# A change to a kernel

A Trainium2 kernel in raw Bass. Each change is traced through the code before it is run; then its result is given, and at the end why.

## The inputs

From the reference program:

~~~python
kernel_name = 'mk_xattn_seq_d4_seqx_r4_6c9fbd'
~~~

The reference program's inputs, by name, type and shape:

~~~text
x: float32 [16, 128, 512]
ctx_2048: float32 [16, 128, 512]
mask_1x1xSxS2_fc1: float32 [1, 1, 128, 128]
mask_Bx1xSxS2_ff1: float32 [16, 1, 128, 128]
mask_Bx1xSxS2_ff0: float32 [16, 1, 128, 128]
mask_BxS2_ik0: int32 [16, 128]
L0_xattn_ln1_s: float32 [512]
L0_xattn_ln1_b: float32 [512]
L0_xattn_w_qkv: float32 [512, 1536]
L0_xattn_b_qkv: float32 [1536]
L0_xattn_w_ao: float32 [512, 512]
L0_xattn_b_ao: float32 [512]
L0_xattn_ln2_s: float32 [512]
L0_xattn_ln2_b: float32 [512]
L0_xattn_w_q: float32 [512, 512]
L0_xattn_b_q: float32 [512]
L0_xattn_w_kv: float32 [512, 1024]
L0_xattn_b_kv: float32 [1024]
L0_xattn_w_co: float32 [512, 512]
L0_xattn_b_co: float32 [512]
L0_xattn_ln3_s: float32 [512]
L0_xattn_ln3_b: float32 [512]
L0_xattn_w1: float32 [512, 2048]
L0_xattn_b1: float32 [2048]
L0_xattn_w2: float32 [2048, 512]
L0_xattn_b2: float32 [512]
L1_xattn_Wq: float32 [512, 512]
L1_xattn_bq: float32 [512]
L1_xattn_Wk: float32 [512, 128]
L1_xattn_bk: float32 [128]
L1_xattn_Wv: float32 [512, 128]
L1_xattn_bv: float32 [128]
L1_xattn_Wo: float32 [512, 512]
L1_xattn_bo: float32 [512]
L1_xattn_gamma: float32 [512]
L1_xattn_beta: float32 [512]
L2_xattn_ln1_w: float32 [512]
L2_xattn_ln1_b: float32 [512]
L2_xattn_ln2_w: float32 [512]
L2_xattn_ln2_b: float32 [512]
L2_xattn_maa_x: float32 [512]
L2_xattn_maa_w1: float32 [512, 160]
L2_xattn_maa_w2: float32 [5, 32, 512]
L2_xattn_maa_stack: float32 [1, 5, 512]
L2_xattn_time_decay: float32 [512]
L2_xattn_td_w1: float32 [512, 64]
L2_xattn_td_w2: float32 [64, 512]
L2_xattn_u: float32 [32, 16, 1]
L2_xattn_Wr: float32 [512, 512]
L2_xattn_Wk: float32 [512, 512]
L2_xattn_Wv: float32 [512, 512]
L2_xattn_Wg: float32 [512, 512]
L2_xattn_Wo: float32 [512, 512]
L2_xattn_gn_w: float32 [512]
L2_xattn_gn_b: float32 [512]
L2_xattn_ffn_maa_k: float32 [512]
L2_xattn_ffn_maa_r: float32 [512]
L2_xattn_Wfk: float32 [512, 512]
L2_xattn_Wfr: float32 [512, 512]
L2_xattn_Wfv: float32 [512, 512]
L3_xattn_q_w: float32 [512, 512]
L3_xattn_q_b: float32 [512]
L3_xattn_kv_w: float32 [512, 1024]
L3_xattn_kv_b: float32 [1024]
L3_xattn_out_w: float32 [512, 512]
L3_xattn_out_b: float32 [512]
L3_xattn_postnorm_w: float32 [512]
L3_xattn_mlp_w1: float32 [512, 2048]
L3_xattn_mlp_b1: float32 [2048]
L3_xattn_mlp_w2: float32 [2048, 512]
L3_xattn_mlp_b2: float32 [512]
~~~

## The kernel

This version passes the check below. Parts that the changes do not touch are left out, as marked.

~~~python
from contextlib import ExitStack
import numpy as np
import concourse.bass as bass
from concourse import mybir
F32 = mybir.dt.float32
I32 = mybir.dt.int32
ALU = mybir.AluOpType
ACT = mybir.ActivationFunctionType
AX = mybir.AxisListType
B = 16
T = 128
D = 512
C = D // 128
SL = 2
NIT = B // SL
TT = SL * T
# ... lines 17 to 33 left out
def wait_count(engine, sem, count):
    if not isinstance(count, int) or count > 0:
        engine.wait_ge(sem, count)
# ... lines 37 to 39 left out
        self.banks, self.items = banks, {item: n for n, item in enumerate(items)}
# ... lines 41 to 45 left out
    def bank(self, item):
        return self.banks[self.index(item)]
# ... lines 48 to 65 left out
        for bank, uses in need.items():
# ... lines 67 to 69 left out
        self.banks, self.where, self.count = banks, {}, {}
# ... lines 71 to 86 left out
        for b, item, ahead in body:
# ... lines 88 to 91 left out
    def bank(self, item):
        return self.banks[self.where[item]]
# ... lines 94 to 109 left out
def is_first(it):
    return isinstance(it, int) and it == 0
# ... lines 112 to 139 left out
def row_stats(nc, dve, rows, stats, touched, sems, it, eps, mean_square=False):
# ... lines 141 to 148 left out
    if mean_square:
        nc.vector.tensor_tensor(stats[:, :, 8:9], stats[:, :, 6:7], stats[:, :, 6:7], ALU.mult).then_inc(var_done, 1)
        dve.wait_ge(var_done, it * 2 + 1)
        nc.vector.scalar_tensor_tensor(stats[:, :, 9:10], stats[:, :, 8:9], eps, stats[:, :, 7:8],
                                       ALU.add, ALU.add).then_inc(var_done, 1)
    else:
        nc.vector.tensor_scalar(stats[:, :, 9:10], stats[:, :, 7:8], eps, None, ALU.add).then_inc(var_done, 2)
# ... lines 156 to 159 left out
class FirstRows:
# ... lines 161 to 164 left out
        self.rstd = sb("first_rstd", [128, SL, 1])
# ... lines 166 to 172 left out
    def scale(self, pool, at, minus_half):
        if at and at[1] is not None:
            rstd_on_pool(self.nc, pool, self.stats, self.rstd, minus_half, self.norm_sems[2], self.rstd_done, at[1])
    def normalise(self, dve, at):
        if not at or at[1] is None:
            return
        _, n, eps, rms = at
        for k in range(SL):
            dve.wait_ge(self.loaded[k], 16 * at[0] + 16)
        row_stats(self.nc, dve, [self.x[:, k, :] for k in range(SL)], self.stats, self.touched, self.norm_sems, n, eps,
                  mean_square=rms)
        dve.wait_ge(self.rstd_done, n + 1)
        for k in range(SL):
            rows = self.x[:, k, :]
            if rms:
                self.nc.vector.tensor_scalar(rows, rows, self.rstd[:, k, :], None, ALU.mult).then_inc(self.xn_done, 1)
            else:
                self.nc.vector.tensor_scalar(rows, rows, self.stats[:, k, 6:7], self.rstd[:, k, :],
                                             ALU.subtract, ALU.mult).then_inc(self.xn_done, 1)
# ... lines 192 to 196 left out
def attention_phase(nc, cfg, const, x_in, x_out, ctx_t, mask, value_bias, weights, own_weights, next_weights):
# ... lines 198 to 200 left out
    NK = 2 * T if latent else T
# ... lines 202 to 225 left out
    with ExitStack() as stack:
        def sb(name, shape, dt=F32):
            return stack.enter_context(nc.sbuf_tensor(f"{kind}_{name}", shape, dt))
        def ps(name, shape):
            return stack.enter_context(nc.psum_tensor(f"{kind}_{name}", shape, F32))
        sem = Semaphores(nc, kind, stack)
# ... lines 232 to 236 left out
        rstd = sb("rstd", [128, SL, 1])
# ... lines 238 to 290 left out
        stored = [sem(f"stored{k}") for k in range(SL)]
# ... lines 292 to 310 left out
        def _(sp):
# ... lines 312 to 345 left out
            def load_residual(it, k):
                seq = sequences(sp, it)
                if not is_first(it):
                    if grouped:
                        sp.wait_ge(y_done, it * 2 - 1 + k)
                    else:
                        sp.wait_ge(stored[k], it * 16)
                sp.dma_start(xres[:, k, :], x_in[seq[k]]).then_inc(xres_loaded[k], 16)
            def store(it, k):
# ... lines 355 to 359 left out
                sp.dma_start(x_out[seq[k]], o[:, k, :]).then_inc(stored[k], 16)
# ... lines 361 to 385 left out
            for k in range(SL):
                sp.wait_ge(stored[k], 16)
# ... lines 388 to 391 left out
            for k in range(SL):
                sp.wait_ge(stored[k], 16 * NIT)
        @block.gpsimd
        def _(pool):
            def norm_scale(it):
                rstd_on_pool(nc, pool, stats, rstd, minus_half, norm_sems[2], rstd_done, it - 1 if normed else it)
            def add_bias(it, u, part):
# ... lines 399 to 401 left out
                nc.gpsimd.tensor_tensor(half, half,
                                        bias[:, u, :].unsqueeze(1).unsqueeze(1).to_broadcast([128, 4, 2, T]),
                                        ALU.add).then_inc(bias_added, 1)
            def residual_bias(it, k):
                pool.wait_ge(xres_loaded[k], it * 16 + 16)
                nc.gpsimd.tensor_tensor(xres[:, k, :], xres[:, k, :], row(cfg["bo"]), ALU.add).then_inc(xres_done, 1)
# ... lines 408 to 547 left out
        def _(dve):
# ... lines 549 to 554 left out
            def norm_stats(it):
                for k in range(SL):
                    dve.wait_ge(x_loaded[k], it * 16)
                row_stats(nc, dve, [x[:, k, :] for k in range(SL)], stats, touched, norm_sems, it - 1, cfg["eps"])
# ... lines 559 to 584 left out
            def output_norm(it):
                dve.wait_ge(rstd_done, it + 1)
                for k in range(SL):
                    wait_count(dve, stored[k], it * 16)
# ... lines 589 to 621 left out
            def scale_and_mask(it, u):
# ... lines 623 to 625 left out
                if latent:
# ... lines 627 to 629 left out
                    nc.vector.scalar_tensor_tensor(out, src, scale, bcast(bias[:, k, :], [128, 8, NK], 1),
                                                   ALU.mult, ALU.add).then_inc(scores_read, 1)
# ... lines 632 to 657 left out
            def normalise(it, k):
                dve.wait_ge(pj.full_sem(("ri", k)), pj.uses_with(it, ("ri", k)))
                nc.vector.tensor_copy(ri[:, :], pj.bank(("ri", k))[:, :]).then_inc(pj.free_sem(("ri", k)), 1)
                dve.wait_ge(pj.free_sem(("ri", k)), pj.uses_with(it, ("ri", k)))
                dve.wait_ge(pj.full_sem(("pv", k)), pj.uses_with(it, ("pv", k)))
                nc.vector.tensor_tensor(o_t[:, k, :, :].rearrange("p c t -> p (c t)"), pj.bank(("pv", k))[:, :],
                                        ri[:, :], ALU.mult).then_inc(pj.free_sem(("pv", k)), 1)
# ... lines 665 to 770 left out
        def _(pe):
# ... lines 772 to 842 left out
            def scores(it, u):
# ... lines 844 to 847 left out
                if grouped:
                    for i in range(2):
                        for r in range(4):
                            product = nc.tensor.matmul(sc[:, r, i * 256:(i + 1) * 256],
                                                       q_t[32 * r:32 * r + 32, 2 * (u % 2) + i, k * T:k * T + T],
                                                       k_pair[32 * r:32 * r + 32, k, :, :], start=True, stop=True)
                else:
                    for i in range(4 // KB):
                        for r in range(4):
                            m = i + (4 // KB) * (u % UPS)
                            product = nc.tensor.matmul(sc[:, r, i * NK:(i + 1) * NK],
# ... lines 859 to 861 left out
                product.then_inc(scores_ready, 1)
# ... lines 863 to 1102 left out
def group_phase(nc, cfg, const, x_in, x_out, ctx_t, mask, value_bias, weights, own_weights, next_weights):
    kind = cfg["kind"]
    NK, NH = T, 32
# ... lines 1106 to 1120 left out
    with ExitStack() as stack:
        def sb(name, shape, dt=F32):
            return stack.enter_context(nc.sbuf_tensor(f"{kind}_{name}", shape, dt))
        def ps(name, shape):
            return stack.enter_context(nc.psum_tensor(f"{kind}_{name}", shape, F32))
        sem = Semaphores(nc, kind, stack)
# ... lines 1127 to 1130 left out
        rstd = sb("rstd", [128, SL, 1])
# ... lines 1132 to 1165 left out
        stored = [sem(f"stored{k}") for k in range(SL)]
# ... lines 1167 to 1183 left out
        def _(sp):
# ... lines 1185 to 1206 left out
            def store(it, k):
                seq = sequences(sp, it)
                sp.wait_ge(y_done, it * 2 + k + 1)
                sp.dma_start(x_out[seq[k]], o[:, k, :]).then_inc(stored[k], 16)
# ... lines 1211 to 1232 left out
            for k in range(SL):
                sp.wait_ge(stored[k], 16)
# ... lines 1235 to 1237 left out
            for k in range(SL):
                sp.wait_ge(stored[k], 16 * NIT)
        @block.gpsimd
        def _(pool):
# ... lines 1242 to 1245 left out
            def scale_output(it, k):
# ... lines 1247 to 1249 left out
                nc.gpsimd.tensor_tensor(o[:, k, :], o[:, k, :], row("g_beta"), ALU.add).then_inc(y_done, 1)
            def residual_bias(it, k):
                pool.wait_ge(xres_loaded[k], it * 16 + 16)
                nc.gpsimd.tensor_tensor(xres[:, k, :], xres[:, k, :], row(cfg["bo"]), ALU.add).then_inc(xres_done, 1)
# ... lines 1254 to 1338 left out
        def _(dve):
# ... lines 1340 to 1357 left out
            def output_norm(it, k):
                dve.wait_ge(rstd_done, it * 2 + k + 1)
                wait_count(dve, stored[k], it * 16)
# ... lines 1361 to 1371 left out
            def scale_and_mask(it, u):
# ... lines 1373 to 1375 left out
                nc.vector.scalar_tensor_tensor(S[:, u, :, :], sc[:, :, :].rearrange("p r (i t) -> p (r i) t", i=4),
                                               scale, bcast(msk[:, k, :], [128, 16, T], 1),
                                               ALU.mult, ALU.add).then_inc(scores_read, 1)
# ... lines 1379 to 1395 left out
            def normalise(it, k):
                dve.wait_ge(pj.free_sem(("ri", k)), pj.uses_with(it, ("ri", k)))
                dve.wait_ge(pj.full_sem(("pv", k)), pj.uses_with(it, ("pv", k)))
                nc.vector.tensor_tensor(o_t[:, k, :, :].rearrange("p c t -> p (c t)"), pj.bank(("pv", k))[:, :],
                                        ri[:, :], ALU.mult).then_inc(pj.free_sem(("pv", k)), 1)
# ... lines 1401 to 1405 left out
            def body(it):
# ... lines 1407 to 1410 left out
                else:
                    normalise(it - 1, 1)
# ... lines 1413 to 1430 left out
                normalise(it, 0)
# ... lines 1432 to 1467 left out
            normalise(NIT - 1, 1)
            first.normalise(dve, following)
# ... lines 1470 to 1473 left out
        def _(pe):
# ... lines 1475 to 1525 left out
            def scores(it, u):
# ... lines 1527 to 1530 left out
                for i in range(2):
                    for r in range(4):
                        product = nc.tensor.matmul(sc[:, r, i * 256:(i + 1) * 256],
                                                   q_t[32 * r:32 * r + 32, 2 * (u % 2) + i, k * T:k * T + T],
                                                   k_pair[32 * r:32 * r + 32, k, :, :], start=True, stop=True)
                product.then_inc(scores_ready, 1)
# ... lines 1537 to 1650 left out
def mlp_phase(nc, cfg, const, x_in, x_out, x_res, weights, own_weights, next_weights):
# ... lines 1652 to 1655 left out
    with ExitStack() as stack:
        def sb(n, shape):
            return stack.enter_context(nc.sbuf_tensor(f"{name}_{n}", shape, F32))
        sem = Semaphores(nc, name, stack)
        x = sb("x", [128, SL, D])
        xr = sb("x_res", [128, SL, D]) if rms else x
# ... lines 1662 to 1665 left out
        rstd = sb("rstd", [128, SL, 1])
# ... lines 1667 to 1669 left out
        banks = [stack.enter_context(nc.psum_tensor(f"{name}_bank{i}", [128, BANK], F32)) for i in range(8)]
# ... lines 1671 to 1676 left out
        stored = sem("stored")
# ... lines 1678 to 1682 left out
        def _(sp):
            def load(it, after=None):
                seq = sequences(sp, it)
                for k in range(SL):
# ... lines 1687 to 1690 left out
                    if rms:
                        sp.dma_start(xr[:, k, :], x_res[seq[k]]).then_inc(r_loaded[k], 16)
            def store(it):
                seq = sequences(sp, it)
                for k in range(SL):
                    sp.wait_ge(po.free_sem(("out", k)), po.uses_with(it, ("out", k)))
                    sp.dma_start(x_out[seq[k]], y[:, k, :]).then_inc(stored, 16)
# ... lines 1698 to 1703 left out
            if following:
                sp.wait_ge(stored, 16 * SL * (NIT - 1))
                first.load(sp, following, x_out)
            store(NIT - 1)
            sp.wait_ge(stored, 16 * B)
        @block.gpsimd
        def _(pool):
            def norm_scale(it):
                rstd_on_pool(nc, pool, stats, rstd, minus_half, norm_sems[2], rstd_done, it - 1)
            def body(it, last=False):
                for k in range(SL):
                    pool.wait_ge((r_loaded if rms else x_loaded)[k], it * 16 + 16)
                    if not isinstance(it, int) or it > 0:
                        pool.wait_ge(po.free_sem(("out", k)), po.uses_with(it - 1, ("out", k)))
                    nc.gpsimd.tensor_tensor(xres[:, k, :], xr[:, k, :], row(cfg["b2"]), ALU.add)\
# ... lines 1719 to 1747 left out
        def _(dve):
            def normalise(it):
                for k in range(SL):
                    dve.wait_ge(x_loaded[k], it * 16 + 16)
                row_stats(nc, dve, [x[:, k, :] for k in range(SL)], stats, touched, norm_sems, it - 1, cfg["eps"],
                          mean_square=rms)
                dve.wait_ge(rstd_done, it)
                for k in range(SL):
                    if not isinstance(it, int) or it > 1:
                        dve.wait_ge(px.full_sem(("x", k)), px.uses_with(it - 1, ("x", k)))
                    if rms:
                        nc.vector.tensor_scalar(xn[:, k, :], x[:, k, :], rstd[:, k, :], None, ALU.mult)\
                            .then_inc(xn_done, 1)
                    else:
                        nc.vector.tensor_scalar(xn[:, k, :], x[:, k, :], stats[:, k, 6:7], rstd[:, k, :],
                                                ALU.subtract, ALU.mult).then_inc(xn_done, 1)
            def body(it, last=False):
                if not last:
                    normalise(it + 1)
                else:
                    first.normalise(dve, following)
                for k in range(SL):
                    dve.wait_ge(po.full_sem(("out", k)), po.uses_with(it, ("out", k)))
                    dve.wait_ge(xres_done, it * 2 + k + 1)
                    wait_count(dve, stored, it * 32)
                    nc.vector.tensor_tensor(y[:, k, :], po.bank(("out", k))[:, :], xres[:, k, :], ALU.add)\
# ... lines 1774 to 1776 left out
        def _(pe):
# ... lines 1778 to 1791 left out
            def body(it, last=False):
                for k in range(SL):
                    pe.wait_ge(px.free_sem(("x", k)), px.uses_with(it, ("x", k)))
                for n in range(HI):
                    item = ("h", n)
                    wait_count(pe, ph.free_sem(item), ph.uses_before(it, item))
                    for i in range(2):
                        f = (2 * n + i) * 128
                        for c in range(C):
                            product = nc.tensor.matmul(ph.bank(item)[:, i * TT:(i + 1) * TT], W1[:, c, f:f + 128],
                                                       src_t[:, c, :, :], start=c == 0, stop=c == C - 1)
                    product.then_inc(ph.full_sem(item), 1)
                if not last:
                    transpose_rows(it + 1)
                for k in range(SL):
                    item = ("out", k)
                    wait_count(pe, po.free_sem(item), po.uses_before(it, item))
                    for c in range(HC):
                        if k == 0 and c % 2 == 0:
                            pe.wait_ge(ph.free_sem(("h", c // 2)), ph.uses_with(it, ("h", c // 2)))
                        product = nc.tensor.matmul(po.bank(item)[:, :], h_t[:, c, k * T:k * T + T], W2[:, c, :],
                                                   start=c == 0, stop=c == HC - 1)
                    product.then_inc(po.full_sem(item), 1)
            transpose_rows(0)
            run_iterations(pe, body)
class StepBanks:
    def __init__(self, name, sem, banks, order):
        self.banks, self.where, self.count = banks, {}, {}
# ... lines 1820 to 1835 left out
    def bank(self, item):
        return self.banks[self.where[item]]
# ... lines 1838 to 1841 left out
    def uses_before(self, n, item):
        if isinstance(n, int):
# ... lines 1844 to 1848 left out
def run_steps(engine, step):
    def sequences(it, off):
        out = [Sequence(it, off + 1 - d) for d in range(5)]
        return out if not isinstance(it, int) else [s if 0 <= s.n < B else None for s in out]
# ... lines 1853 to 1859 left out
def recurrence_phase(nc, cfg, const, x_in, x_out, ctx, state_t, weights, own_weights, next_weights):
# ... lines 1861 to 1872 left out
    with ExitStack() as stack:
        def sb(n, shape, dt=F32):
            return stack.enter_context(nc.sbuf_tensor(f"rec_{n}", shape, dt))
        def ps(n, shape):
            return stack.enter_context(nc.psum_tensor(f"rec_{n}", shape, F32))
# ... lines 1878 to 1884 stand in the diff
        sx_t = sb("sx_t", [128, C, T])
        w1_shift = sb("w1_shift", [128, C, NMIX * DM])
# ... lines 1887 to 1896 left out
        s0 = sb("s0", [128, SL, C, HS])
        decay = [sb(f"decay{i}", [128, JH, T]) for i in range(C)]
        S = [sb(f"S{i}", [128, JH, T]) for i in range(4)]
        vb = [sb(f"vb{i}", [128, JH, T]) for i in range(2)]
        og = sb("og", [128, C, T])
        sq = sb("sq", [128, C, T])
        og_t = sb("og_t", [128, C, T])
        hy4 = sb("hy4", [128, 4, NHR])
# ... lines 1905 to 1911 stand in the diff
        w_shift = sb("w_shift", [128, 2, C])
        w_same = sb("w_same", [128, 2, C])
        b_same = sb("b_same", [128, 2, C])
        first = sb("first", [128, 2, C])
        y = xn2 = sb("y", [128, D])
# ... lines 1917 to 1929 stand in the diff
        x_loaded = sem("x_loaded")
        st1_loaded = sem("st1_loaded")
        s0_loaded = [sem(f"s0_loaded{k}") for k in range(SL)]
        xr_loaded = sem("xr_loaded")
        st0_loaded = sem("st0_loaded")
        stored = sem("stored")
# ... lines 1936 to 1941 stand in the diff
        xn_done, xn2_done = sem("xn_done"), sem("xn2_done")
        first_done, first2_step, first2_done = sem("first_done"), sem("first2_step"), sem("first2_done")
# ... lines 1944 to 1967 left out
        def freed(engine, s, item):
            engine.wait_ge(banks.free_sem(item), banks.uses_before(s.n, item) + 1)
        class Before:
            def __init__(self, s, by=1):
                self.n = s.n - by
# ... lines 1973 to 1975 left out
        def _(sp):
            v_by_head = const["v_by_head"]
            def at(s):
                return s.n if isinstance(s.n, int) else sp.snap(s.n)
            def load_rows(s):
# ... lines 1981 to 1983 left out
                if not (isinstance(s.n, int) and s.n == 1):
                    full(sp, Before(s), "x")
# ... lines 1986 to 1990 left out
            def load_residual(s):
                seq = at(s)
                if not is_first(s.n):
                    freed(sp, Before(s), "o")
                sp.dma_start(xr[:, :], x_in[seq]).then_inc(xr_loaded, 16)
# ... lines 1996 to 1999 left out
            def store(s):
                seq = at(s)
                freed(sp, s, "fv")
                sp.dma_start(x_out[seq], y[:, :]).then_inc(stored, 16)
# ... lines 2004 to 2007 left out
            def write_v(s):
                seq = at(s)
                freed(sp, s, "v")
# ... lines 2011 to 2023 left out
            def step(ahead, front, middle, back, tail):
                if ahead:
                    load_rows(ahead)
                    load_first(ahead)
# ... lines 2028 to 2030 left out
                if tail:
                    store(tail)
                    if isinstance(tail.n, int) and tail.n == B - 2:
                        sp.wait_ge(stored, 16 * (B - 2))
# ... lines 2035 to 2041 left out
            sp.wait_ge(stored, 16 * B)
        @block.gpsimd
# ... lines 2044 to 2052 stand in the diff
                pool.wait_ge(scan_done, s.n * NU + u + 1)
                nc.gpsimd.tensor_tensor(S[u % 4][:, :, :], S[u % 4][:, :, :],
                                        bcast(r_t[:, s.k, UNITS[u][0], :], [128, JH, T], 1), ALU.mult)\
                    .then_inc(prod_done, 1)
            def bonus_values(s):
                freed(pool, s, "c")
                wait_count(pool, og_done, s.n)
                nc.gpsimd.tensor_tensor(bv[:, :, :], v_t[:, s.k, :, :], bcast(c_sb[:, :], [128, C, T], 1), ALU.mult)\
                    .then_inc(bv_done, 1)
            def first_columns(s):
# ... lines 2063 to 2067 left out
                if not is_first(s.n):
                    full(pool, Before(s), "fv")
                nc.gpsimd.tensor_tensor(f_in[:, :, :, 0:1], first[:, :, :].unsqueeze(3), b_same[:, :, :].unsqueeze(3),
                                        ALU.add).then_inc(first2_done, 1)
            def step(ahead, front, middle, back, tail):
                if back:
                    multiply_states(back, NU - 1)
                if middle:
                    multiply_states(middle, 0)
                if middle:
                    multiply_states(middle, 1)
# ... lines 2079 to 2084 stand in the diff
                if back:
# ... lines 2086 to 2098 stand in the diff
        def _(act):
            if next_weights:
# ... lines 2101 to 2107 left out
            def make_decay(s, m):
                wait_count(act, scan_done, (s.n - 1) * NU + C + m + 1)
                if m == 0:
                    freed(act, s, "z")
                nc.scalar.activation(decay[m][:, :, 1:T], bcast(e_t[:, m, 0:T - 1], [128, JH, T - 1], 1),
                                     ACT.Exp, scale=-1.0).then_inc(decay_done, 1)
            def rows_front(s):
                act.wait_ge(st1_loaded, s.n * 16 + 16)
                if not is_first(s.n):
                    freed(act, Before(s), "mix3")
                    freed(act, Before(s), "mix4")
# ... lines 2119 to 2126 left out
            def normalise(n, out, rows, scale, scale_done, out_done):
                act.wait_ge(scale_done, n * 2 + 2)
                nc.scalar.activation(out[:, :], rows[:, :], ACT.Identity, scale=scale[:, 0:1], bias=scale[:, 1:2])\
                    .then_inc(out_done, 1)
            def normalise_front(s):
                normalise(s.n - 1, x, x, rstd, rstd_done, xn_done)
            def normalise_back(s):
                wait_count(act, stored, s.n * 16)
                normalise(s.n, xn2, x1, rstd2, rstd2_done, xn2_done)
            def shifted_back(s):
                full(act, s, "x2")
                if not is_first(s.n):
                    full(act, Before(s), "fv")
                for q in range(2):
# ... lines 2141 to 2144 left out
            def low_rank_tanh(s):
                full(act, s, "mx")
                nc.scalar.activation(low_rows[:, :, 0:DM],
                                     banks.bank("mx")[:, 0:NMIX * DM].rearrange("p (f d) -> p f d", f=NMIX), ACT.Tanh)\
                    .then_inc(banks.free_sem("mx"), 1)
            def low_rank_copy(s):
                full(act, s, "lt")
                for tile in range(3):
                    p = 128 if tile < 2 else 64
                    last = nc.scalar.copy(low[tile][0:p, :], banks.bank("lt")[0:p, tile * T:(tile + 1) * T])
                    last.then_inc(low_done if tile < 2 else banks.free_sem("lt"), 1)
# ... lines 2156 to 2176 left out
            def gate(s):
                full(act, s, "g")
                if not (isinstance(s.n, int) and s.n < 2):
                    freed(act, Before(s, 2), "nw")
                nc.scalar.activation(g2[:, s.k, :, :], chunks(banks.bank("g")), ACT.Tanh, scale=0.5)\
                    .then_inc(gate_tanh, 1)
            def bonus(s):
                full(act, s, "c")
                wait_count(act, bv_done, s.n)
                nc.scalar.copy(c_sb[:, :], banks.bank("c")[:, 0:T]).then_inc(banks.free_sem("c"), 1)
            def squares(s):
                freed(act, s, "mean")
                nc.scalar.activation(sq[:, :, :], og[:, :, :], ACT.Square).then_inc(sq_done, 1)
            def affine(s):
                freed(act, s, "rt")
# ... lines 2192 to 2195 left out
            def relu_square(s):
                full(act, s, "fk")
                nc.scalar.activation(f_in[:, 0, :, :], chunks(banks.bank("fk")), ACT.Relu).then_inc(banks.free_sem("fk"), 1)
                freed(act, s, "fk")
                nc.scalar.activation(f_in[:, 0, :, :], f_in[:, 0, :, :], ACT.Square).then_inc(kk_done, 1)
            def sigmoid_tanh(s):
                full(act, s, "fr")
                nc.scalar.activation(y[:, :], banks.bank("fr")[:, :], ACT.Tanh, scale=0.5)\
                    .then_inc(banks.free_sem("fr"), 1)
            def step(ahead, front, middle, back, tail):
                if middle:
                    first_states(middle, 0)
                    first_states(middle, 1)
                if front:
# ... lines 2210 to 2215 stand in the diff
                if back:
                    squares(back)
# ... lines 2218 to 2230 left out
                    first_states(middle, 5)
                if back:
# ... lines 2233 to 2250 stand in the diff
                    first_states(middle, 7)
                if front:
# ... lines 2253 to 2260 left out
        def _(dve):
            def norm_stats(n, rows, tile, dummy, sems):
                stat_done, aggr_done, var_done = sems
                nc.vector.bn_stats(tile[:, 0:6], rows[:, :]).then_inc(stat_done, 1)
                dve.wait_ge(stat_done, n + 1)
# ... lines 2266 to 2272 stand in the diff
                norm_stats(s.n - 1, x, stats, touched, front_norm)
            def shift_front(s):
# ... lines 2275 to 2277 left out
            def mix(s, f):
                at = MIX_AT[f]
                full(dve, s, f"mix{f}")
                if at == 0:
                    freed(dve, s, "x")
# ... lines 2283 to 2291 left out
                nc.vector.tensor_tensor(xm[at % 2][:, :, :], bank, xa_t[:, :, 1:T + 1], ALU.add)\
                    .then_inc(banks.free_sem(f"mix{f}"), 1)
            def make_gate(s):
                dve.wait_ge(gate_tanh, s.n + 1)
                nc.vector.scalar_tensor_tensor(g2[:, s.k, :, :], g2[:, s.k, :, :], 1.0, chunks(banks.bank("g")),
                                               ALU.add, ALU.mult).then_inc(banks.free_sem("g"), 1)
# ... lines 2298 to 2306 left out
            def scan(s, u):
# ... lines 2308 to 2314 left out
                nc.vector.tensor_tensor_scan(St[:, :, :].rearrange(flat), decay[m][:, :, :].rearrange(flat),
                                             St[:, :, :].rearrange(flat), 0.0,
                                             ALU.mult, ALU.add).then_inc(scan_done, 1)
            def bonus_products(s):
                freed(dve, s, "r")
                nc.vector.tensor_tensor(rk[:, :, :], r_t[:, s.k, :, :], chunks(k_bank[s.k]), ALU.mult).then_inc(rk_done, 1)
            def gather(s):
                dve.wait_ge(reduced, s.n * NU + NU)
                dve.wait_ge(bv_done, s.n + 1)
                nc.vector.tensor_tensor(og[:, :, :], chunks(rec_out), bv[:, :, :], ALU.add).then_inc(og_done, 1)
            def head_centre(s):
                full(dve, s, "mean")
                nc.vector.tensor_tensor(og[:, :, :], og[:, :, :], bcast(banks.bank("mean")[:, 0:T], [128, C, T], 1),
                                        ALU.subtract).then_inc(banks.free_sem("mean"), 1)
            def head_rsqrt(s):
                at = s.n * NEWTON
                full(dve, s, "var")
                nc.vector.tensor_scalar(hv, banks.bank("var")[:, 0:NHR], 1e-5, None, ALU.add).then_inc(newton_done, 1)
                dve.wait_ge(newton_done, at + 1)
                nc.vector.tensor_scalar(hy.bitcast(I32), hv.bitcast(I32), -0.5, 1597463007.0,
                                        ALU.mult, ALU.add).then_inc(newton_done, 1)
                for i in range(3):
# ... lines 2337 to 2341 left out
                    if i < 2:
                        nc.vector.scalar_tensor_tensor(hy, ha, 1.5, hy, ALU.add, ALU.mult).then_inc(newton_done, 1)
                nc.vector.scalar_tensor_tensor(hy4[:, :, :], bcast(ha, [128, 4, NHR], 1), 1.5,
                                               bcast(hy, [128, 4, NHR], 1), ALU.add, ALU.mult)\
# ... lines 2346 to 2350 left out
            def gated(s):
                full(dve, s, "nw")
                freed(dve, s, "g")
                nc.vector.scalar_tensor_tensor(og_t[:, :, :], chunks(banks.bank("nw")), 0.5, g2[:, s.k, :, :],
                                               ALU.mult, ALU.mult).then_inc(banks.free_sem("nw"), 1)
            def residual(s):
                full(dve, s, "o")
                dve.wait_ge(xr_loaded, s.n * 16 + 16)
                if not is_first(s.n):
                    freed(dve, Before(s), "fv")
                nc.vector.tensor_tensor(x1[:, :], banks.bank("o")[:, :], xr[:, :], ALU.add)\
                    .then_inc(banks.free_sem("o"), 1)
                freed(dve, s, "o")
                norm_stats(s.n, x1, stats2, touched2, back_norm)
            def mix_back(s, q):
                if q == 0:
                    dve.wait_ge(shifted_done, s.n + 1)
                    dve.wait_ge(first2_done, s.n + 1)
                for c in range(C):
                    last = nc.vector.scalar_tensor_tensor(f_in[:, q, c, :], banks.bank("x2")[:, c * 128:c * 128 + 128],
                                                          w_same[:, q, c:c + 1], f_in[:, q, c, :], ALU.mult, ALU.add)
                last.then_inc(ffn_done if q == 0 else banks.free_sem("x2"), 1)
            def output(s):
                full(dve, s, "fv")
                freed(dve, s, "fr")
                product = banks.bank("fv")[:, :]
                nc.vector.scalar_tensor_tensor(product, y[:, :], 1.0, product, ALU.add, ALU.mult).then_inc(u_done, 1)
                dve.wait_ge(u_done, s.n + 1)
                nc.vector.scalar_tensor_tensor(y[:, :], product, 0.5, x1[:, :], ALU.mult, ALU.add)\
                    .then_inc(banks.free_sem("fv"), 1)
            def step(ahead, front, middle, back, tail):
# ... lines 2382 to 2391 stand in the diff
                    head_centre(back)
                if middle:
# ... lines 2394 to 2408 left out
                if middle:
                    inputs(middle, 3)
# ... lines 2411 to 2433 stand in the diff
                if middle:
                    scan(middle, 6)
# ... lines 2436 to 2439 left out
                if middle:
                    inputs(middle, 7)
# ... lines 2442 to 2447 stand in the diff
            dve.wait_ge(zero_done, 1)
            nc.vector.memset(low_rows[:, :, DM:DM + 1], 1.0).then_inc(setup_done, 1)
# ... lines 2450 to 2468 left out
        def _(pe):
# ... lines 2470 to 2499 left out
            def low_rank(s):
                begin(s, "mx")
                pe.wait_ge(first_done, s.n * 3 + 2)
                parts = [(w, c, t) for w, t in ((maa_w1, 1), (w1_shift, 0)) for c in range(C)]
                for n, (w, c, t) in enumerate(parts):
                    last = nc.tensor.matmul(banks.bank("mx")[:, 0:NMIX * DM], xa_t[:, c, t:t + T], w[:, c, :],
                                            start=n == 0, stop=n == len(parts) - 1)
                done("mx", last)
            def low_rank_t(s):
                begin(s, "lt")
                for tile in range(3):
                    p = 128 if tile < 2 else 64
                    last = nc.tensor.transpose(banks.bank("lt")[0:p, tile * T:(tile + 1) * T],
                                               low_rows[:, 2 * tile:2 * tile + p // 64, :].rearrange("p f d -> p (f d)"),
                                               ident)
                done("lt", last)
# ... lines 2516 to 2522 left out
            def begin_mix(s, f):
# ... lines 2524 to 2526 left out
                else:
                    freed(pe, s, "lt")
# ... lines 2529 to 2534 left out
            def decay_low(s):
                begin(s, "d")
                freed(pe, s, "mix1")
# ... lines 2538 to 2541 left out
            def decay_and_mix(s, f):
                begin(s, "z")
                freed(pe, s, "d")
# ... lines 2545 to 2552 left out
            def project(s, w, f, half):
                if half == 0:
                    begin(s, w)
                    freed(pe, s, f"mix{f}")
# ... lines 2557 to 2559 left out
            def keys(s, half):
                if half == 0:
                    wait_count(pe, a_done, (s.n - 1) * NU)
                    wait_count(pe, rk_done, s.n - 1)
                    freed(pe, s, "mix0")
# ... lines 2565 to 2567 left out
            def bonus(s):
                begin(s, "c")
                pe.wait_ge(rk_done, s.n + 1)
                for c in range(C):
                    last = nc.tensor.matmul(banks.bank("c")[:, 0:T], bonus_sum[:, c, :], rk[:, c, :],
                                            start=c == 0, stop=c == C - 1)
                done("c", last)
# ... lines 2575 to 2583 left out
            def mean(s):
                begin(s, "mean")
                pe.wait_ge(og_done, s.n + 1)
                for c in range(C):
                    last = nc.tensor.matmul(banks.bank("mean")[:, 0:T], head_mean, og[:, c, :],
                                            start=c == 0, stop=c == C - 1)
                done("mean", last)
            def variance(s):
                begin(s, "var")
                pe.wait_ge(sq_done, s.n + 1)
                for c in range(C):
                    last = nc.tensor.matmul(banks.bank("var")[:, 0:NHR], sq[:, c, :], head_mean[:, 0:NHR],
# ... lines 2596 to 2601 left out
            def out_rows(s, *now):
                if now[0] == 0:
                    begin(s, "o")
                    freed(pe, s, "nw")
                rows(s, "o", W["o"], og_t, now)
            def normed_t(s):
                pe.wait_ge(xn2_done, s.n + 1)
                transpose(s, "x2", xn2)
            def ffn_keys(s, half):
                if half == 0:
                    begin(s, "fk")
                    pe.wait_ge(ffn_done, s.n + 1)
                last = features(banks.bank("fk"), W["fk"], f_in[:, 0, :, :], half)
                if half == 1:
                    done("fk", last)
            def ffn_gate(s, *now):
                if now[0] == 0:
                    begin(s, "fr")
                    freed(pe, s, "x2")
                rows(s, "fr", W["fr"], f_in[:, 1, :, :], now)
            def ffn_values(s, *now):
                if now[0] == 0:
                    begin(s, "fv")
                    pe.wait_ge(kk_done, s.n + 1)
                rows(s, "fv", W["fv"], f_in[:, 0, :, :], now)
# ... lines 2627 to 2640 stand in the diff
                    mean(back)
                if middle:
                    sum_heads(middle, 0)
                if tail:
                    ffn_values(tail, 0, 1)
# ... lines 2646 to 2649 left out
                if tail:
                    ffn_values(tail, 2, 3)
# ... lines 2652 to 2680 left out
                if front:
                    project(front, "g", 4, 0)
# ... lines 2683 to 2689 stand in the diff
                    ffn_keys(back, 0)
                    ffn_keys(back, 1)
# ... lines 2692 to 2698 stand in the diff
    def __init__(self, sem, name, pairs, late=()):
        self.loads = [(sem(f"weights_{name}{n}"), dst, src, n in late) for n, (dst, src) in enumerate(pairs)]
# ... lines 2701 to 2707 left out
def build(nc, a, out):
    with ExitStack() as stack:
        def sb(name, shape, dt=F32):
            return stack.enter_context(nc.sbuf_tensor(name, shape, dt))
        def sem(name):
            return stack.enter_context(nc.semaphore(name))
# ... lines 2714 to 2745 left out
        rec_names = ["k", "v", "r", "g", "o", "fk", "fr", "fv"]
# ... lines 2747 to 2813 left out
def layout(i):
# ... lines 2815 to 2880 left out
    for name, key in (("k", "Wk"), ("v", "Wv"), ("r", "Wr"), ("g", "Wg"), ("o", "Wo"),
                      ("fk", "Wfk"), ("fr", "Wfr"), ("fv", "Wfv")):
# ... lines 2883 to 2897 left out
~~~

## The check

Each version is built for the chip and then run in the instruction-level simulator with its race detector on. The run must end, and the outputs must be finite and agree with the reference within bounds. A version can fail by a data race, a semaphore race, a deadlock, NaN or inf, wrong values, a read of memory that it has not written, or a refusal by the build. The simulator fills memory that was never written with NaN and refuses most reads of bytes that still belong to an earlier tile.

## Change 1, to the kernel above

~~~diff
--- before.py
+++ after.py
@@ -1878,7 +1878,8 @@
         sem = Semaphores(nc, "rec", stack)
         x = sb("x", [128, D])
         stats = sb("stats", [128, 10])
-        rstd = sb("rstd", [128, 2])
+        rstd = sb("rstd", [128, 3])
+        minus_one = sb("minus_one", [128, 1])
         touched = sb("touched", [128, 1])
         st1 = sb("st1", [128, C])
         xa_t = sb("xa_t", [128, C, T + 1])
@@ -1905,7 +1906,7 @@
         xr = sb("xr", [128, D])
         x1 = sb("x1", [128, D])
         stats2 = sb("stats2", [128, 10])
-        rstd2 = sb("rstd2", [128, 2])
+        rstd2 = sb("rstd2", [128, 3])
         touched2 = sb("touched2", [128, 1])
         st0 = sb("st0", [128, C])
         f_in = sb("f_in", [128, 2, C, T])
@@ -1917,13 +1918,13 @@
         rec_out = ps("rec_out", [128, BANK])
         k_bank = [ps(f"k{i}", [128, BANK]) for i in range(SL)]
         banks = StepBanks("rec", sem, {b: ps(f"bank_{b}", [128, BANK]) for b in "abcdn"}, [
-            ("a", "mx", 0), ("a", "lt", 0), ("b", "mix1", 0), ("a", "mix2", 0), ("n", "mean", 2),
+            ("a", "mx", 0), ("a", "lt", 0), ("b", "mix1", 0), ("a", "mix2", 0), ("n", "c", 1), ("n", "mean", 2),
             ("d", "fv", 3), ("c", "d", 0), ("n", "var", 2), ("b", "z", 0),
             ("n", "rt", 2), ("n", "nw", 2), ("a", "mix0", 0), ("b", "v", 0),
             ("c", "o", 2), ("b", "mix3", 0),
             ("a", "mix4", 0), ("d", "r", 0),
             ("c", "x2", 2), ("a", "g", 0),
-            ("b", "c", 1), ("b", "x", -1), ("d", "fk", 2),
+            ("b", "x", -1), ("d", "fk", 2),
             ("c", "fr", 2)])
         hy = banks.bank("var")[:, NHR:2 * NHR]
         hv, ha, hb = (sb(name, [128, NHR])[:, :] for name in ("hv", "ha", "hb"))
@@ -1936,6 +1937,7 @@
         v_written = sem("v_written")
         vb_loaded = [sem(f"vb_loaded{i}") for i in range(2)]
         zero_done = sem("zero_done")
+        one_done = sem("one_done")
         front_norm = (sem("stat_done"), sem("aggr_done"), sem("var_done"))
         back_norm = (sem("stat2_done"), sem("aggr2_done"), sem("var2_done"))
         rstd_done, rstd2_done = sem("rstd_done"), sem("rstd2_done")
@@ -2044,9 +2046,10 @@
         def _(pool):
             def rsqrt(n, tile, out, var_done, out_done):
                 pool.wait_ge(var_done, n + 1)
+                nc.gpsimd.tensor_tensor(out[:, 2:3], tile[:, 6:7], minus_one[:, :], ALU.mult)
                 nc.gpsimd.tensor_tensor(out[:, 0:1], tile[:, 9:10], minus_half[:, 0:1], ALU.pow).then_inc(out_done, 1)
                 pool.wait_ge(out_done, n * 2 + 1)
-                nc.gpsimd.tensor_tensor(out[:, 1:2], tile[:, 8:9], out[:, 0:1], ALU.mult).then_inc(out_done, 1)
+                nc.gpsimd.tensor_tensor(out[:, 1:2], out[:, 2:3], out[:, 0:1], ALU.mult).then_inc(out_done, 1)
             def multiply_states(s, u):
                 if u == 0:
                     freed(pool, s, "r")
@@ -2079,6 +2082,7 @@
                 if back:
                     first_columns(back)
                 if middle:
+                    bonus_values(middle)
                     multiply_states(middle, 2)
                 if middle:
                     multiply_states(middle, 3)
@@ -2086,13 +2090,13 @@
                     rsqrt(back.n, stats2, rstd2, back_norm[2], rstd2_done)
                 if middle:
                     multiply_states(middle, 4)
-                if middle:
-                    multiply_states(middle, 5)
                 if ahead and not is_first(ahead.n):
                     rsqrt(ahead.n - 1, stats, rstd, front_norm[2], rstd_done)
                 if middle:
+                    multiply_states(middle, 5)
                     multiply_states(middle, 6)
-                    bonus_values(middle)
+            nc.gpsimd.memset(minus_one[:, :], -1.0).then_inc(one_done, 1)
+            pool.wait_ge(one_done, 1)
             pool.wait_ge(setup_done, SETUP)
             run_steps(pool, step)
         @block.scalar
@@ -2210,6 +2214,8 @@
                     low_rank_tanh(front)
                     low_rank_copy(front)
                 if middle:
+                    bonus(middle)
+                if middle:
                     make_decay(middle, 3)
                 if tail:
                     sigmoid_tanh(tail)
@@ -2233,18 +2239,15 @@
                     normalise_back(back)
                 if front:
                     receptance(front)
+                if ahead and not is_first(ahead.n):
+                    normalise_front(ahead)
                 if back:
                     shifted_back(back)
                 if middle:
                     first_states(middle, 6)
                 if front:
                     make_decay(front, 0)
-                if ahead and not is_first(ahead.n):
-                    normalise_front(ahead)
-                if front:
                     gate(front)
-                if middle:
-                    bonus(middle)
                 if ahead:
                     rows_front(ahead)
                 if middle:
@@ -2266,7 +2269,6 @@
                 nc.vector.tensor_copy(dummy[:, 0:1], tile[:, 0:1])
                 nc.vector.bn_aggr(tile[:, 6:8], tile[:, 0:6]).then_inc(aggr_done, 1)
                 dve.wait_ge(aggr_done, n + 1)
-                nc.vector.tensor_scalar(tile[:, 8:9], tile[:, 6:7], -1.0, None, ALU.mult)
                 nc.vector.tensor_scalar(tile[:, 9:10], tile[:, 7:8], 1e-5, None, ALU.add).then_inc(var_done, 1)
             def stats_front(s):
                 dve.wait_ge(x_loaded, s.n * 16)
@@ -2382,10 +2384,10 @@
                 if middle:
                     inputs(middle, 0)
                     scan(middle, 0)
+                if back:
+                    gather(back)
                 if front:
                     mix(front, 1)
-                if back:
-                    gather(back)
                 if middle:
                     inputs(middle, 1)
                 if back:
@@ -2411,23 +2413,20 @@
                     scan(middle, 3)
                 if front:
                     mix(front, 3)
+                if back:
+                    residual(back)
                 if tail:
                     output(tail)
                 if middle:
                     inputs(middle, 4)
-                if back:
-                    residual(back)
-                if middle:
                     scan(middle, 4)
                 if front:
                     mix(front, 4)
+                if ahead and not is_first(ahead.n):
+                    stats_front(ahead)
                 if middle:
                     inputs(middle, 5)
                     scan(middle, 5)
-                    bonus_products(middle)
-                if ahead and not is_first(ahead.n):
-                    stats_front(ahead)
-                if middle:
                     inputs(middle, 6)
                 if back:
                     mix_back(back, 0)
@@ -2442,6 +2441,8 @@
                     scan(middle, 7)
                 if ahead:
                     shift_front(ahead)
+                if front:
+                    bonus_products(front)
             for tile in decay:
                 nc.vector.memset(tile[:, :, 0:1], 0.0)
             nc.vector.memset(low_rows[:, :, :], 0.0).then_inc(zero_done, 1)
@@ -2627,14 +2628,18 @@
             def step(ahead, front, middle, back, tail):
                 if front:
                     low_rank(front)
+                if tail:
+                    ffn_gate(tail, 1)
+                if front:
+                    low_rank_t(front)
                 if back:
                     sum_heads(back, NU - 1)
-                if front:
-                    low_rank_t(front)
                 if tail:
                     ffn_gate(tail, 2)
                 if front:
                     mix_pair(front, 1, 2)
+                if middle:
+                    bonus(middle)
                 if tail:
                     ffn_gate(tail, 3)
                 if back:
@@ -2683,7 +2688,6 @@
                     project(front, "g", 4, 1)
                 if middle:
                     sum_heads(middle, 5)
-                    bonus(middle)
                 if ahead:
                     rows_t(ahead)
                 if back:
@@ -2692,7 +2696,7 @@
                 if middle:
                     sum_heads(middle, 6)
                 if back:
-                    ffn_gate(back, 0, 1)
+                    ffn_gate(back, 0)
             pe.wait_ge(setup_done, SETUP)
             run_steps(pe, step)
 class WeightLoad:
~~~

### Trace

1. The hunks, in order.
- `rstd`, `rstd2` grow to three columns; `minus_one` [128,1] is new.
- Item "c" moves from bank b to bank n, before "mean", lag 1.
- Semaphore `one_done` is new.
- Pool `rsqrt` writes `out[:, 2:3] = mean * minus_one` and uses it in place of `tile[:, 8:9]`.
- Pool step: `bonus_values(middle)` moves before `multiply_states(middle, 2)`; the ahead `rsqrt` moves before unit 5; `minus_one` gets a memset.
- ACT: `bonus(middle)` moves before `make_decay(middle, 3)`; `normalise_front` moves before `shifted_back`.
- DVE `norm_stats` loses the write of `tile[:, 8:9]`.
- DVE step: `gather(back)` precedes `mix(front, 1)`; `residual(back)` precedes `output(tail)`; `stats_front` precedes `inputs(middle, 5)`; `bonus_products` becomes a front call at the step's end.
- PE: `ffn_gate(tail, 1)` comes after `low_rank`; `sum_heads(back, NU - 1)` comes after `low_rank_t`; `bonus(middle)` comes after `mix_pair`; `ffn_gate(back, 0)` stays at the end.

2. Growth is a few bytes per partition. `minus_one` is written by `nc.gpsimd.memset(minus_one[:, :], -1.0).then_inc(one_done, 1)`, and Pool waits for `one_done` at 1 before `run_steps`. Every reader is on Pool after that wait, including across Q7 cores.

3. `rsqrt`: is `out[:, 2:3]` complete when the third instruction reads it? It has no increment. The `pow` behind it increments `out_done`, and Pool waits for n*2+1. The Trainium skill's GPSIMD page says each core starts N+1 only after finishing its share of N, and an instruction completes when all eight cores do. The `pow`'s completion therefore covers the earlier product. `tile[:, 6:7]` comes from `bn_aggr`, which DVE waits out through `aggr_done` before `var_done`; Pool waits for `var_done` at n+1. All operands are in SBUF, and the value is still minus mean. The removed column 8 has no printed reader left in this phase.

4. Bank n now carries c(middle), then mean, var, rt, nw (back). PE issues `bonus(middle)` before `mean(back)`, matching the list. For n=5 in middle, `begin(s, "c")` must see nw(3) freed by `gated` in the preceding step; mean(4) then waits for c(5), freed by ACT `bonus`. `hy` also lives in bank n, but its use lies within the var stretch, before `gated`. The counting code of `StepBanks` is left out.

5. `bonus_products(front)`, n=5: `freed(dve, s, "r")` proves that ACT has copied r, so `r_t` is present. Is `rk` still being read by PE `bonus(4)`? That call comes before `mix_pair`'s successors and before r(5) is projected. The Trainium skill's tensor page states that MATMULs complete in program order, so r(5) done implies bonus(4) done. `k_bank` must have been filled by `keys(front)`; whether both halves precede the r projection is in left-out lines, so this point stays unsettled and carries no weight.

6. `bonus_values(5)` in its middle step waits for c(5) freed and `og_done` at 5. The latter comes from `gather(back=4)`, which needs `reduced` at 4*NU+NU and `bv_done` at 5. Value 5 of `bv_done` comes from `bonus_values(4)`, one step earlier. `sum_heads(4, NU - 1)` needs Pool's first product of the step, before `bonus_values`. No cycle appears here. ACT `bonus(5)` wants `bv_done` at 5, also met. The single `bv` is protected by the `og_done` wait.

7. ACT `normalise_front(ahead)` needs `rstd_done` from Pool's `rsqrt(ahead.n - 1)`, fed by `stats_front`; all three move earlier. Their left-out neighbours prevent a complete order proof, but no printed line closes a loop.

8. `ffn_gate`: piece 0 goes at the end of the back step, and pieces 1, 2 and 3 in the tail step. The order 0, 1, 2, 3 is retained, so the start remains on the first piece.

9. DVE `residual(back)` before `output(tail)`. Printed in `residual`: `if not is_first(s.n): freed(dve, Before(s), "fv")`. `Before(s)` has n = s.n - 1. `run_steps` builds `Sequence(it, off + 1 - d) for d in range(5)` for ahead, front, middle, back, tail, so tail.n = back.n - 1. The wait concerns exactly the tail sequence's "fv".

10. Who increments `banks.free_sem("fv")` for that sequence? The last instruction of `output(s)`: `nc.vector.scalar_tensor_tensor(y[:, :], product, 0.5, x1[:, :], ...)` with `.then_inc(banks.free_sem("fv"), 1)`. It is on the same DVE queue. The old step issued `output(tail)`, `inputs(middle, 4)`, `residual(back)`; the new one issues `residual(back)`, then `output(tail)`.

11. First trip: back.n = 0, tail absent. `is_first(0)` skips the wait, and this step passes it. Next step: back.n = 1, tail.n = 0. DVE reaches `freed(dve, Before(s), "fv")`, which wants `uses_before(0, "fv") + 1`, one more than before sequence 0's use. The increment belongs to `output(0)`, queued behind this wait. A middle trip with back.n = 7 asks for output 6 in the same way, and a last trip with back.n = 15 for output 14.

12. Could another increment meet the count if the semaphore is shared by bank d? Its later users there are r(front) and fk(back). Their frees follow PE writes which must wait for fv to be released, so they cannot come first. The printed step has no other `output` call. Everything DVE feeds afterwards, mix 4 and units 4 to 7 included, stops too, and the store waits for the same "fv".

13. Is the wait redundant with data that could already be final? It protects `x1`, which `output(tail)` still reads and `residual(back)` overwrites. The swap thus contradicts a real dependence, and the wait turns it into a stop, not a wrong value.

14. Weighing: the `rsqrt` column, the bank n move and the early bonus chain hold as far as printed lines show. The DVE self-wait at back.n = 1 is certain on every schedule. The forecast is a deadlock: DVE waits for an increment that only its own later instruction can give.

Verdict before the run: it deadlocks (chance of passing: 2 in 100).

### Result

The version deadlocked.

~~~text
DeadlockException: Deadlock detected!
simulate(): machine quiescent with 19 timeline(s) still parked — deadlock:
  core 0 I-11085: parked on SemWait { wait: SyncWait { sync_type: semaphore, id: 148, ant_name: Some("rec_rec_free_d"), wait_mode: sem_ge_imm, wait_value: Some(5), wait_reg: None }, receive_overhead_ns: 12 }
  core 0 I-7325: parked on SemWait { wait: SyncWait { sync_type: semaphore, id: 148, ant_name: Some("rec_rec_free_d"), wait_mode: sem_ge_imm, wait_value: Some(5), wait_reg: None }, receive_overhead_ns: 0 }
  core 0 I-7682: parked on SemWait { wait: SyncWait { sync_type: semaphore, id: 201, ant_name: Some("rec_var2_done"), wait_mode: sem_ge_imm, wait_value: Some(2), wait_reg: None }, receive_overhead_ns: 35 }
  core 0 I-8227: parked on SemWait { wait: SyncWait { sync_type: semaphore, id: 140, ant_name: Some("rec_stored"), wait_mode: sem_ge_imm, wait_value: Some(16), wait_reg: None }, receive_overhead_ns: 4 }
[cut]
~~~

## Trying a fix

Steps 9 to 11 hold. `rec_rec_free_d` at 5 is `uses_before(0, "fv") + 1`: r(0), r(1), r(2), fk(0), then fv(0). `rec_var2_done` at 2 is `rsqrt` for back 1; `rec_stored` at 16 likely `normalise_back`. The list is cut. `output(tail)` must precede `residual(back)`.

~~~diff
--- before.py
+++ after.py
@@ -2414,8 +2414,8 @@
                 if front:
                     mix(front, 3)
+                if tail:
+                    output(tail)
                 if back:
                     residual(back)
-                if tail:
-                    output(tail)
                 if middle:
                     inputs(middle, 4)
~~~

DVE now issues `output(tail)`, whose increment satisfies the `fv` wait in `residual(back)` before `x1` is overwritten. Both still precede `inputs(middle, 4)`, so the earlier residual stays. No count or allocation changes. The remaining risk is a fault hidden behind the stop: the left-out PE order around `out_rows` and the keys, the moved item "c", or the product without an increment in `rsqrt`. The printed lines support each of them. Chance of passing: 85 in 100.

The patched version passed the check.

The pass confirms that `output(tail)` ahead of `residual(back)` removes the stop, in the simulator only, as the patched version was not run on a chip. The patch cures the fault. It gives up running `residual(back)` ahead of `output(tail)`, but `residual(back)` stays before `inputs(middle, 4)`. No run tested the other hunks alone. The forecast's "The printed lines support each of them" is too strong: the PE order around `out_rows` and the keys, and the counting code behind item "c", are left out.

## Why change 1 failed

A wait must not stand ahead, on one in-order queue, of the only instruction that can satisfy it. This comes from the code and the message; the Trainium skill's page "DVE: scalar operands, raw-bit mode, write accounting and state across instructions" bears it out: the DVE's queue is one in-order queue. Before the change, `output(tail)` came first in the step, so its increment was already queued ahead of the wait. A chip would hang too, by that rule; not run.

The trace in hindsight. The trace's forecast was right. Steps 9 to 11 decided it, with step 12 excluding another source of the increment. Step 4 rested on left-out counting code, step 12 on the left-out `begin`, and steps 5 and 7 left orders open. The first result bears out step 12, since no other increment brought `rec_rec_free_d` to 5; it stops at back 1 and settles none of the others. The patched version keeps the moves of steps 4, 5 and 7, so its pass answers the doubts there, for the simulator only. Step 3's reliance on the `pow` completion also remains in it.

To carry over. When calls are swapped within one engine's pipelined step, check each moved call's waits against the increments that the same engine now issues later in that step. Try the first trip on which the guard no longer skips the wait.
